# A change to a kernel

A Trainium2 kernel in Tile. Each change is traced through the code before it is run; then its result is given, and at the end why.

## The kernel

This version passes the check below. Parts that the changes do not touch are left out, as marked.

~~~python
from collections import deque
from contextlib import ExitStack
from functools import partial
import concourse.bass as bass
import concourse.tile as tile
from concourse import mybir
from concourse.bass import ds
from concourse.masks import make_identity
from concourse._compat import with_exitstack
F32 = mybir.dt.float32
I32 = mybir.dt.int32
BF16 = mybir.dt.bfloat16
# ... lines 13 to 18 left out
P = 128
D = 64
# ... lines 21 to 27 left out
W = 32
BITS = 5
FAR = 2.0**100
GS = 4
LB = 4
TC = 6
CE = TC * P
HT = TC // 2
HE = HT * P
FB = 4
KB = 4
WB = 8
NW = 8
WT = 2
NP = NW // WT
QUOTA = P // 2 // WT
CELLS = 2 * NW - 1
HALF = NW // 2
GC = 16
ROWS = 8
PICKS = ((8,), (12,), (12,))
# ... lines 49 to 54 stand in the diff
    tc: tile.TileContext,
    x: bass.AP,
    src: bass.AP,
    dst: bass.AP,
    ea: bass.AP,
    Wq: bass.AP,
    bq: bass.AP,
# ... lines 62 to 71 left out
):
    nc = tc.nc
    N = out.shape[0]
    NB = x.shape[0] // P
    NC = dst.shape[0]
    GS = 4
    groups = [(g, min(GS, NB - g)) for g in range(0, NB, GS)]
    J = -(-NC * NB // P)
    const = ctx.enter_context(tc.tile_pool(name="const", bufs=1))
    dram = ctx.enter_context(tc.tile_pool(name="dram", bufs=1, space=bass.MemoryType.DRAM))
    state = ctx.enter_context(tc.tile_pool(name="state", bufs=1))
    psum = ctx.enter_context(tc.tile_pool(name="psum", bufs=2, space=bass.MemoryType.PSUM))
# ... lines 84 to 89 left out
    for i, (w, b) in enumerate(((Wv, bv), (Wk, bk), (Ws, bs))):
# ... lines 91 to 118 left out
    sk = state.tile([P, NB, D], F32, name="sk")
# ... lines 120 to 124 left out
    with tc.tile_pool(name="plan", bufs=1) as plan:
        NK = -(-NC // P)
        rows = plan.tile([P, NK, CH], I32, name="rows")
        first = plan.tile([P, NK], F32, name="first")
        last = plan.tile([P, NK], F32, name="last")
        nc.vector.memset(first, NONE)
        nc.vector.memset(last, -1.0)
        for k in range(NK):
            n = min(P, NC - k * P)
            nc.sync.dma_start(rows[:n, k, :], dst[k * P : k * P + n, :])
            nc.vector.tensor_reduce(first[:n, k : k + 1], rows[:n, k, :], AX.X, ALU.min)
            nc.vector.tensor_reduce(last[:n, k : k + 1], rows[:n, k, :], AX.X, ALU.max)
        nc.vector.tensor_scalar(first, first, -float(P), None, ALU.add)
        base = plan.tile([P, NB], F32, name="base")
        nc.gpsimd.iota(base, pattern=[[P, NB]], base=0, channel_multiplier=0, allow_small_or_imprecise_dtypes=True)
        chunk = plan.tile([P, NK], F32, name="chunk")
        nc.gpsimd.iota(chunk, pattern=[[P, NK]], base=0, channel_multiplier=1, allow_small_or_imprecise_dtypes=True)
# ... lines 142 to 192 left out
        both = plan.tile([P, J, 2], I32, name="both")
# ... lines 194 to 221 left out
    for layer in range(L):
        table = dram.tile([NB * P, 2 * D], F32, name=f"table{layer}")
        with tc.tile_pool(name=f"node{layer}", bufs=2) as work:
# ... lines 225 to 256 left out
        with tc.tile_pool(name=f"ahead{layer}", bufs=1) as ahead, tc.tile_pool(name=f"edge{layer}", bufs=2) as work:
# ... lines 258 to 279 left out
            def attend(pipe, iv, loaded):
                feat, to, _ = loaded
# ... lines 282 to 295 left out
                featT = work.tile([P, CH], F32, name="featT")
# ... lines 297 to 336 left out
        with tc.tile_pool(name=f"post{layer}", bufs=2) as work:
            inv = work.tile([P, NB], F32, name="inv", bufs=1)
            nc.vector.tensor_scalar(inv, meta[:, :, 2], 1.0e-30, None, ALU.max)
            nc.vector.reciprocal(inv, inv)
            for g, n in groups:
# ... lines 342 to 353 left out
                po = ps("g")
# ... lines 355 to 367 left out
    with tc.tile_pool(name="end", bufs=1) as work:
# ... lines 369 to 406 left out
):
    nc = tc.nc
    N = out.shape[0]
    NB = x.shape[0] // P
    tiles = dst.shape[0] * T
    NT = (tiles - 1) // (LB * TC)
    REST = tiles - NT * LB * TC
    assert NT > LEAD[0] and REST <= TC
    NC = NT * LB + 1
    NK = -(-NC // P)
    R = P + 2
# ... lines 418 to 420 left out
    groups = [(g, min(GS, end - g)) for g in range(0, end, GS)] + [(end, NB - end)]
# ... lines 422 to 431 left out
    const = ctx.enter_context(tc.tile_pool(name="const", bufs=1))
    dram = ctx.enter_context(tc.tile_pool(name="dram", bufs=1, space=bass.MemoryType.DRAM))
    state = ctx.enter_context(tc.tile_pool(name="state", bufs=1))
    inputs = ctx.enter_context(tc.tile_pool(name="inputs", bufs=1))
# ... lines 436 to 439 left out
    work = ctx.enter_context(tc.tile_pool(name="work", bufs=2))
    small = ctx.enter_context(tc.tile_pool(name="small", bufs=3))
    gates = ctx.enter_context(tc.tile_pool(name="gates", bufs=4 * LB))
    nodes = ctx.enter_context(tc.tile_pool(name="nodes", bufs=2))
    early = ctx.enter_context(ExitStack())
    sorts = early.enter_context(tc.tile_pool(name="sorts", bufs=2))
    psum = [early.enter_context(tc.tile_pool(name="psum0", bufs=1, space=bass.MemoryType.PSUM))]
    stock = [early.enter_context(tc.tile_pool(name="picks0", bufs=2))]
# ... lines 448 to 454 left out
    U0 = LEAD[0]
    STEP = -(-(N - WB * P) // (NW - 1))
    assert WB * P < 2 * STEP and (NW - 1) * STEP + WB * P <= NB * P
    parts = [inputs.tile([P, 2, HALF * WB, D], F32R, name="parts")]
# ... lines 459 to 477 left out
    def fetch(layer, k):
        c0, m = batches[k]
        feat = feats.tile([P, LB * TC * 2 * D], F32, name="feat")
        if layer or placed(layer, k):
            half = feat[:, LB * TC * D :]
# ... lines 483 to 514 left out
    def indices(layer, k, c):
        i = (k * LB + c) * TC
        if not layer and k < U0:
# ... lines 518 to 523 left out
    def await_turn(layer, k):
        pending.extend((layer, k, c) for c in range(batches[k][1]))
    def release(layer, upto, copy=nc.vector.tensor_copy):
        while pending and pending[0][0] == layer and pending[0][1] * LB + pending[0][2] < upto:
            layer, k, c = pending.pop(0)
            index, i = indices(layer, k, c)
            n = size(k)
            gate = gates.tile([P, TC], I32, name="gate")
            copy(gate[:, :n], index[:, i : i + n])
            gather(layer, k, c, gate, 0)
# ... lines 534 to 536 left out
    nc.gpsimd.iota(count, pattern=[[0, 1]], base=0, channel_multiplier=1, allow_small_or_imprecise_dtypes=True)
    spot = const.tile([P, HT], F32, name="spot")
    nc.gpsimd.iota(
        spot, pattern=[[P, HT]], base=NW * QUOTA, channel_multiplier=1, allow_small_or_imprecise_dtypes=True
    )
    ruler = const.tile([P, HE], FP16, name="ruler")
    nc.gpsimd.iota(ruler, pattern=[[1, HE]], base=0, channel_multiplier=0, allow_small_or_imprecise_dtypes=True)
    rank = const.tile([P, NH], F32, name="rank")
    nc.gpsimd.iota(rank, pattern=[[P, NH]], base=0, channel_multiplier=1, allow_small_or_imprecise_dtypes=True)
    rows = [start[:, k * CE : (k + 1) * CE].bitcast(I32) for k in range(NK)]
    nc.vector.memset(rows[NK - 1], N)
    for k in range(NK):
        n = min(P, NC - k * P)
        whole = min(n, NT * LB - k * P)
        e0 = k * P * CE
        nc.sync.dma_start(rows[k][:whole, :], dst[e0 : e0 + whole * CE].rearrange("(c e) -> c e", e=CE))
        if whole < n:
            e0 += whole * CE
# ... lines 555 to 573 left out
    def rows_of(g, n):
        y = nodes.tile([P, GS, D], F32, name="xr")[:, :n]
        nc.sync.dma_start(y, x[g * P : (g + n) * P, :].rearrange("(j p) d -> p j d", p=P))
        return y
    entered = {g: rows_of(g, n) for g, n in groups[:2]}
# ... lines 579 to 583 left out
    places = dram.tile([NC, BITS + 1, CE], BF16, name="places")
    base = const.tile([1, NC], I32, name="base")
    spare_row = nodes.tile([P, 2, GS, R], F32, name="both", bufs=1).rearrange("p h j c -> p (h j c)")
    assert 5 * NC <= 4 * GS * R and NC <= GS * P
    ends = spare_row[0:1, : 2 * NC].rearrange("o (c two) -> o c two", two=2)
    span = const.tile([P, NK, 2], F32, name="span")
    tables = [dram.tile([(NB + 1) * P, R], F32, name=f"part{h}") for h in range(2)]
    empty = const.tile([P, R], F32, name="empty")
# ... lines 592 to 601 stand in the diff
            nc.vector.memset(bits[:m, BITS, :], 1.0)
            for b in reversed(range(BITS)):
                here = start[:, at] if b == BITS - 1 else place
                nc.vector.tensor_scalar(bits[:m, b, :], here[:m], 2.0**b, None, ALU.is_ge)
                if b:
                    nc.vector.scalar_tensor_tensor(place[:m], bits[:m, b, :], -(2.0**b), here[:m], ALU.mult, ALU.add)
            nc.sync.dma_start(places[k * P : k * P + m, :, i * half : (i + 1) * half], bits[:m])
# ... lines 609 to 619 left out
    code = nodes.tile([P, GS * P], F32, name="qs", bufs=1)[:, : 2 * P]
    nc.vector.memset(code, 0.0)
    for j in range(LB):
        strip = slice(j * W, (j + 1) * W)
        for at in (j * (BITS + 1), P + j * W):
            nc.vector.tensor_copy(code[strip, at : at + BITS + 1], bit[strip, :])
# ... lines 626 to 644 left out
    nc.sync.dma_start(
        ends.rearrange("p c two -> p (c two)"), spans[:NC, :].rearrange("(o c) two -> o (c two)", o=1)
    )
    def mask_out(k):
        n = min(P, NC - k * P)
        nc.vector.tensor_scalar(
            start[:n, k * CE : (k + 1) * CE], rows[k][:n], float(N), span[:n, k, 0:1], ALU.min, ALU.subtract
        )
    eq = const.tile([D, L, P], F32, name="eq")
    be = const.tile([P, L], F32, name="be")
    def widen(i):
# ... lines 656 to 658 left out
        room = nodes.tile([P, GS * P], F32, name="qs", bufs=1)
        e, wqT = room[:D, :P], room[:D, P : P + D]
# ... lines 661 to 668 left out
        nc.tensor.matmul(
            pw[:, P + D + 1 : P + D + 2],
            bqT[:, i : i + 1].to_broadcast([D, P]),
# ... lines 672 to 677 left out
    def judge():
        for _ in range(3):
            yield
        first, last = ends[:, :, 0], ends[:, :, 1]
        odd = nodes.tile([P, GS * P], F32, name="wT", bufs=1)[0:1].bitcast(BF16)[:, : 2 * NC]
        odd = odd.rearrange("o (k c) -> o k c", k=2)
        nc.vector.memset(odd, 0.0)
        limit = spare_row[0:1, 2 * NC :].bitcast(mybir.dt.int16)[:, :NC]
        nc.vector.memset(limit, 0.0)
        for (g, n), c in zip(groups, done):
            if c < NC:
                nc.vector.memset(limit[:, c:], float((g + n) * P))
                yield
        nc.vector.tensor_tensor(odd[:, 0, :], limit, first, ALU.is_gt)
        yield
        nc.vector.memset(limit, float((GS - 1) * P))
        for k in range(2, len(groups) + 1):
            nodes_ready = (groups[k][0] - 1) * P if k < len(groups) else NB * P
            nc.vector.memset(limit[:, LB * k :], float(nodes_ready))
            yield
        nc.vector.tensor_tensor(odd[:, 1, :], first, limit, ALU.is_gt)
        nc.vector.tensor_tensor(odd[:, 0, :], odd[:, 0, :], odd[:, 1, :], ALU.max)
        yield
        nc.vector.scalar_tensor_tensor(odd[:, 1, :], last, -float(W), first, ALU.add, ALU.is_ge)
        nc.vector.tensor_tensor(odd[:, 0, :], odd[:, 0, :], odd[:, 1, :], ALU.max)
        yield
        nc.vector.scalar_tensor_tensor(
            odd[:, 1, : NC - 2], first[:, : NC - 2], float(W), first[:, 2:], ALU.add, ALU.is_gt
        )
        nc.vector.tensor_tensor(odd[:, 0, :], odd[:, 0, :], odd[:, 1, :], ALU.max)
        yield
        nc.vector.tensor_reduce(worst, odd.rearrange("o k c -> o (k c)"), AX.X, ALU.max)
# ... lines 710 to 712 left out
    ROW_ONE, ROW_P, ROW_H, ROW_K = BITS, BITS + 1, BITS + 2, BITS + 3
    NG = -(-NT * LB // GC)
    few = const.tile([1, NW, NG], F32, name="few")
    bound = const.tile([P, CELLS + 1], F32, name="bound")
    left = const.tile([1, CELLS, 2 * GC], BF16, name="left")
# ... lines 718 to 722 left out
    odd = const.tile([P, GC * TC], BF16, name="odd")
    kbs = const.tile([P, NT, NP, LB], mybir.dt.uint8, name="kbs")
    four = const.tile([P, KB], F32, name="four")
    shift = const.tile([P, TC, 2], F32, name="shift")
    stamps = [const.tile([P, LB * TC, W], BF16, name=f"stamp{i}") for i in range(2)]
    def tools():
# ... lines 729 to 732 left out
        second = small.tile([P, 1], F32, name="second", bufs=1)
# ... lines 734 to 739 left out
        nc.vector.memset(odd.rearrange("p (c j s) -> p c j s", j=2, s=TC)[:, :, 1], 1.0)
        nc.vector.memset(bound[:, 0:1], -1.0)
        nc.vector.memset(bound[:, CELLS:], FAR)
        nc.vector.tensor_scalar(bound[:, 1:CELLS:2], ruler[:, 1:NW], float(STEP), None, ALU.mult)
        nc.vector.tensor_scalar(
            bound[:, 2:CELLS:2], ruler[:, : NW - 1], float(STEP), float(WB * P), ALU.mult, ALU.add
        )
        nc.vector.memset(left[:, 0], 0.0)
        at = [ident[:, i::W] for i in range(ROW_K + 1)]
        nc.vector.scalar_tensor_tensor(keyc[:, 0], at[ROW_H], float(P), at[ROW_P], ALU.mult, ALU.add)
        whole = small.tile([P, LB], F32, name="whole", bufs=1)
        nc.vector.scalar_tensor_tensor(whole, at[ROW_H], float(KB), at[ROW_K], ALU.mult, ALU.add)
        nc.vector.scalar_tensor_tensor(pickc[:, 0], whole, float(P), at[ROW_P], ALU.mult, ALU.add)
        nc.vector.tensor_copy(pickc[:, 1], at[ROW_K])
# ... lines 754 to 757 left out
            nc.vector.memset(stamp, 0.0)
            nc.vector.memset(stamp[:, :, ROW_ONE], 1.0)
    marks = {}
    def mark(g):
        c0 = g * GC
        m = min(GC, NT * LB - c0)
        n = m * TC
        H = 2 * m
        k, r0 = c0 // P, c0 % P
        S = src_b[:, c0 * TC : c0 * TC + n]
        misc = sorts.tile([P, ROWS, GC * TC], BF16, name="misc")[:, :, :n]
        pos = sorts.tile([P, GC * TC], F32, name="pos")[:, :n]
        room = sorts.tile([P, NW + 2, GC * TC], F32, name="spare", bufs=1)
        spare = room[:, :, :n]
        wide = room[:, :NW].rearrange("p r c -> p (r c)")
        past = wide.bitcast(BF16).rearrange("p (q i h) -> p q i h", q=2 * NW, i=HT)[:, :, :, :H]
        ranks = wide.bitcast(FP16).rearrange("p (i q h) -> p i q h", q=2 * NW, i=HT)[:, :, :, :H]
        kinds = sorts.tile([P, CELLS, HT, 2 * GC], BF16, name="kinds", bufs=1)[:, :, :, :H]
        flags = sorts.tile([P, 4, GC * TC], BF16, name="flags", bufs=1)
        adds = flags.rearrange("p r (i h) -> p r i h", i=HT)[:, :, :, :H]
        sofar = small.tile([1, NW, 2 * GC], F32, name="sofar", bufs=1)[:, :, :H]
        by = "p (h i) -> p h i"
        across = "p (h i) -> p i h"
        r, u, v = spare[:, NW], spare[:, NW + 1], spare[:, 0]
        nc.vector.tensor_tensor(
            past,
            S.rearrange(across, i=HT).unsqueeze(1).to_broadcast([P, CELLS + 1, HT, H]),
            bound.unsqueeze(2).unsqueeze(3).to_broadcast([P, CELLS + 1, HT, H]),
            ALU.is_ge,
        )
        yield
        nc.vector.tensor_tensor(kinds, past[:, :CELLS], past[:, 1:], ALU.subtract)
        yield
        nc.vector.tensor_tensor(adds, past[:, 1:NW:2], past[:, NW + 1 :: 2], ALU.add)
        yield
        nc.vector.tensor_tensor(adds[:, :2], adds[:, :2], adds[:, 2:], ALU.add)
        yield
        nc.vector.tensor_tensor(u.rearrange(across, i=HT), adds[:, 0], adds[:, 1], ALU.add)
        total = ps("a")[0:1, : CELLS * H].rearrange("o (q h) -> o q h", q=CELLS)
        for j in range(HT):
            nc.tensor.matmul(total, ones[:, 0:1], kinds[:, :, j], start=(j == 0), stop=(j == HT - 1))
        tally = room[0:1, : CELLS * 2 * GC // (GC * TC)].rearrange("o r c -> o (r c)")[:, : CELLS * H]
        tally = tally.rearrange("o (q h) -> o q h", q=CELLS)
        nc.scalar.copy(tally, total)
        over = left[:, :, :H]
        yield
        yield
        for w in range(NW):
            nc.vector.scalar_tensor_tensor(
                sofar[:, w], tally[:, 2 * w], -float(QUOTA), over[:, 2 * w], ALU.add, ALU.add
            )
            yield
            if w < NW - 1:
                nc.vector.scalar_tensor_tensor(
                    over[:, 2 * w + 2], sofar[:, w], 0.0, tally[:, 2 * w + 1], ALU.min, ALU.add
                )
                yield
        nc.vector.tensor_scalar(over[:, 1:CELLS:2], sofar[:, : NW - 1], 0.0, None, ALU.min)
        yield
        nc.vector.tensor_reduce(few[:, : NW - 1, g], over[:, 2:CELLS:2], AX.X, ALU.min)
        nc.vector.tensor_reduce(few[:, NW - 1 :, g], sofar[:, NW - 1 :], AX.X, ALU.min)
        yield
        for i in range(HT):
            before = ps("a")[:, : CELLS * H].rearrange("p (q h) -> p q h", q=CELLS)
# ... lines 822 to 825 left out
            nc.vector.tensor_tensor(ranks[:, i, :CELLS], before, kinds[:, :, i], ALU.mult)
            yield
        nc.vector.tensor_tensor(
            ranks[:, :, : NW - 1], ranks[:, :, : NW - 1], ranks[:, :, NW:CELLS], ALU.add
        )
        yield
        nc.vector.tensor_tensor(ranks[:, :, :4], ranks[:, :, :4], ranks[:, :, 4:NW], ALU.add)
# ... lines 833 to 850 left out
        nc.vector.tensor_tensor(
            pos.rearrange(by, i=HT), spot.unsqueeze(1).to_broadcast([P, H, HT]), taken, ALU.subtract
        )
        nc.vector.scalar_tensor_tensor(r, u, float(QUOTA), r, ALU.mult, ALU.add)
        which, turned = spare[:, 2].bitcast(I32), spare[:, 3]
# ... lines 856 to 859 left out
        nc.vector.tensor_scalar(turned, which, -2.0 * QUOTA, float(QUOTA), ALU.mult, ALU.add)
        yield
        nc.vector.tensor_tensor(turned, turned, odd[:, :n], ALU.mult)
        yield
        nc.vector.tensor_tensor(r, r, turned, ALU.add)
# ... lines 865 to 867 left out
        nc.vector.copy_predicated(pos, wide.bitcast(I32), r)
# ... lines 869 to 875 left out
        nc.scalar.copy(misc[:, ROW_P - 1], whole[1])
# ... lines 877 to 879 left out
        nc.scalar.copy(misc[:, ROW_H - 1], other[0])
        yield
        nc.vector.tensor_scalar(other[1], whole[0], shift_by, KB - 1, ALU.logical_shift_right, ALU.bitwise_and)
        nc.scalar.copy(misc[:, ROW_K - 1], other[1])
# ... lines 884 to 886 left out
        place = pn[:, : TC * wide].rearrange("p (t c) -> p c t", t=TC)[:, r0 - w0 : r0 - w0 + m]
        for t in range(TC):
# ... lines 889 to 907 left out
    class Part:
        def __init__(self, move, h, i):
            self.move, self.h, self.i = move, h, i
        def load(self):
            h = self.h
            self.raw = sorts.tile([P, 2, HT * D], F32, name="raw", bufs=4)
            e0 = (self.move.c0 + 2 * self.i) * CE
            mine = ea[e0 : e0 + 2 * CE].rearrange("(c h t p) d -> h p c t d", c=2, h=2, p=P)[h]
            for c in range(2):
                nc.sync.dma_start(self.raw[:, c].rearrange("p (t d) -> p t d", d=D), mine[:, c])
        def prepare(self, stage):
            def upper(whole):
                return whole.bitcast(BF16)[:, :, 1::2]
            if stage == 0:
                self.rest = sorts.tile([P, 2, HT * D], F32, name="rest", bufs=2)
                nc.vector.tensor_tensor(self.rest, self.raw, upper(self.raw), ALU.subtract)
            elif stage == 1:
                end = sorts.tile([P, 2, HT * D], BF16, name="end", bufs=2)
                nc.vector.tensor_tensor(end, self.rest, upper(self.rest), ALU.subtract)
                self.thirds = upper(self.raw), upper(self.rest), end
    class Move:
        def __init__(self, k, n):
            self.k, self.c0 = k, k * LB
            self.eT = [None, None]
            self.stamp = stamps[n % 2]
            self.hits = {}
            self.parts = [Part(self, h, i) for h in range(2) for i in range(2)]
        def impress(self):
            misc, self.pos = marks[self.c0 // GC]
            self.at = (self.c0 % GC) * TC
            spots = slice(self.at, self.at + LB * TC)
            nc.scalar.copy(self.stamp[:, :, :BITS], misc[:, :BITS, spots].rearrange("p r c -> p c r"))
            nc.scalar.copy(
                self.stamp[:, :, ROW_P : ROW_K + 1], misc[:, BITS:, spots].rearrange("p r c -> p c r")
            )
        def hit(self, h, c, t):
            hit = sorts.tile([P, HE], BF16, name="hit", bufs=15)
            at = self.at + c * TC + h * HT + t
            nc.vector.tensor_scalar(hit, ruler, self.pos[:, at : at + 1], None, ALU.is_equal)
            self.hits[h, c, t] = hit
        def products(self, h, i):
            if i:
                pm = self.pm = ps("m")
                for t in range(HT):
                    for c in range(LB):
                        nc.tensor.matmul(
                            pm[c * W : (c + 1) * W, :HE],
                            self.stamp[:, c * TC + h * HT + t, :],
# ... lines 956 to 960 left out
            for t in range(HT):
                for part in range(3):
                    for j in range(2):
                        nc.tensor.matmul(
                            px[j * D : (j + 1) * D, :HE],
                            self.parts[2 * h + i].thirds[part][:, j, t * D : (t + 1) * D],
# ... lines 967 to 970 left out
        def drain(self, h, i):
            def halves(t):
                return t.rearrange("p (t h e) -> p t h e", h=2, e=QUOTA)[:, :, h]
            def spread(t):
                return t[:, :HE].rearrange("p (t e) -> p t e", e=QUOTA)
            if i:
                if not h:
                    self.to = sorts.tile([P, CE], BF16, name="to", bufs=1)
                nc.scalar.copy(halves(self.to), spread(self.pm))
            if not h:
                self.eT[i] = sorts.tile([P, CE], F32, name="eT")
            nc.scalar.copy(halves(self.eT[i]), spread(self.px))
            if h:
                c = self.c0 + 2 * i
                nc.scalar.dma_start(eaS[c : c + 2].rearrange("c d e -> (c d) e"), self.eT[i])
        def across(self, i, h):
            pn = ps("a")
            for t in range(HT):
                at = (h * HT + t) * P
                nc.tensor.transpose(pn[:, t * P : (t + 1) * P], self.eT[i][:, at : at + P], ident)
            there = slice(h * HT, (h + 1) * HT)
            if placed(0, self.k):
# ... lines 993 to 999 stand in the diff
            if not placed(0, self.k):
                nc.scalar.dma_start(
                    kept.rearrange("p (j t d) -> p j t d", j=2, d=D)[:, :, there],
                    eN.rearrange("p (j t d) -> p j t d", j=2, d=D),
                )
            elif h:
                nc.scalar.dma_start(kept, eN)
        def shade(self, h):
            if not h:
                self.mask = tos.tile([P, CE], BF16, name="mask", bufs=1)
            pm = ps("m")
            cols = slice(h * HE, (h + 1) * HE)
            nc.tensor.matmul(pm[:, :HE], codeW, self.to[:, cols], start=True, stop=True)
            nc.scalar.copy(self.mask[:, cols], pm[:, :HE])
            if h:
                nc.scalar.dma_start(maskS[self.k], self.mask)
        def index(self):
            k = self.k
            n = NP
            pi = ps("g")[:, : TC * 3 * LB].rearrange("p (t v c) -> p t v c", t=TC, v=3)
# ... lines 1020 to 1023 left out
            for t in range(TC):
# ... lines 1025 to 1031 left out
            mine = src_b[:, k * LB * TC : (k + 1) * LB * TC]
            nc.vector.tensor_tensor(
                mine.rearrange("p (c j t) -> p t c j", j=2, t=TC),
                pi[:, :, 0].rearrange("p t (c j) -> p t c j", j=2),
                shift.unsqueeze(2).to_broadcast([P, TC, LB // 2, 2]),
# ... lines 1037 to 1042 left out
            key = small.tile([LB, n, P], FP16, name="key", bufs=1)
# ... lines 1044 to 1048 left out
                self.index()
            elif (h, i) == (0, 0):
                self.shade(t - 1)
            if (h, i, t) in ACROSS:
                self.across(*ACROSS[h, i, t])
                if ACROSS[h, i, t] == (1, 1):
                    crossed.add(self.k)
# ... lines 1056 to 1063 stand in the diff
            g = move.c0 // GC
            if g not in [a for a, _ in marked]:
                marked.append((g, move))
        todo = [part for move in moves for part in move.parts]
        steps = [(part, t) for part in todo for t in range(HT)]
        for part in todo[:4]:
            part.load()
        tools()
        yield
        yield from mark(marked.pop(0)[0])
        for stage in range(2):
            todo[0].prepare(stage)
        moves[0].impress()
        def hit(s, j):
            part, t = steps[s]
            part.move.hit(part.h, 2 * part.i + j, t)
        for s in range(2):
            for j in range(2):
                hit(s, j)
        opened.append(True)
# ... lines 1084 to 1090 stand in the diff
            for s in range(n * 4 * HT, (n + 1) * 4 * HT):
                part, t = steps[s]
                if part is move.parts[3] and not t and n + 1 < len(moves):
                    for _ in marking if moves[n + 1].c0 // GC not in marks else ():
                        pass
                    moves[n + 1].impress()
                for j in range(2):
# ... lines 1098 to 1104 stand in the diff
                if n:
                    moves[n - 1].put(part.h, part.i, t)
                if t == 1:
                    move.drain(part.h, part.i)
                q = s // HT
                if q + 1 < len(todo):
                    todo[q + 1].prepare(t)
# ... lines 1112 to 1114 left out
                next(marking, None)
                yield
        for part in moves[-1].parts:
            for t in range(HT):
                moves[-1].put(part.h, part.i, t)
        opened.append(True)
        yield
        least = small.tile([1, 1], F32, name="least", bufs=1)
        nc.vector.tensor_reduce(least, few.rearrange("o q g -> o (q g)"), AX.X, ALU.min)
        nc.vector.tensor_scalar(least, least, 0.0, None, ALU.is_lt)
        nc.vector.tensor_tensor(worst, worst, least, ALU.max)
        nc.vector.tensor_copy(irregular, worst)
    woven = deque()
    def weave(n=1):
        while n and woven:
            woven.popleft()[1]()
# ... lines 1131 to 1150 stand in the diff
        if held and (len(held) > 1 or not lacking):
            split(*held.pop(0))
        if not lacking:
            return
        w = lacking[0]
        if all((layer - 1, g) in written for g, _ in groups if g * P < w * STEP + WB * P):
            lacking.pop(0)
            y = start[:, w % SLOTS * WB * D :][:, : WB * D].rearrange("p (j d) -> p j d", d=D)
            nc.sync.dma_start(y, range_of(layer, w))
            held.append((w, y))
    class Picker:
        def __init__(self, layer):
            self.layer = layer
            self.room = 4 if layer else 2
            self.plan = {k: depth(picked(layer, k)) for k in range(len(batches)) if picked(layer, k)}
            self.todo = [(k, t) for k in self.plan for t in range(self.plan[k][0])]
            self.free = list(range(self.room))
# ... lines 1168 to 1171 left out
            self.late = []
            self.ready = set(keys)
        def aim(self):
            while self.free and self.todo and (self.layer, self.todo[0][0]) in self.ready:
                k, t = self.todo.pop(0)
                n = 2 * sum(t < most for most in self.plan[k]) * P
                if k not in self.which:
                    m = NP * LB
                    which = small.tile([P, m, KB], F32, name="which", bufs=2)
                    nc.vector.tensor_tensor(
                        which,
                        kbs[:, k].rearrange("p v c -> p (v c)").unsqueeze(2).to_broadcast([P, m, KB]),
                        four[:, :KB].unsqueeze(1).to_broadcast([P, m, KB]),
# ... lines 1185 to 1187 left out
                at = self.free.pop(0)
                hot = stock[0].tile([P, NH, LB * P], F32R, name=f"hot{at}", bufs=1)[:, :, :n]
                first = t * LB * P
                for h in range(NH):
                    nc.vector.tensor_scalar(
                        hot[:, h], keys[self.layer, k][:, first : first + n], rank[:, h : h + 1], None, ALU.is_equal
                    )
                self.hots[k, t] = at, hot
        def swap(self, left=0):
            while len(self.swaps) > left:
# ... lines 1198 to 1203 left out
        def evacuate(self):
            if not self.late:
                return
            k, pair, t, m, px, which = self.late.pop()
# ... lines 1208 to 1210 left out
            def choose(b):
# ... lines 1212 to 1214 left out
                nc.vector.copy_predicated(
                    found,
                    which[:, :, :, b].bitcast(I32).unsqueeze(3).to_broadcast([P, 2, m, D]),
                    px[:, :, :, b],
                )
                if b == KB - 1 and t + m == self.plan[k][pair]:
                    self.swaps.append((k, pair, t + m))
            woven.extend((pair, partial(choose, b)) for b in range(KB))
            if self.layer or len(opened) > 1:
# ... lines 1224 to 1228 left out
        def picks(self, k):
            room = 2 if self.layer else 1
            return [
                (pair, t, min(room, most - t))
                for pair, most in enumerate(self.plan.get(k, ()))
                for t in range(0, most, room)
            ]
        def batch(self, k):
            for pair, t0, m in self.picks(k):
# ... lines 1238 to 1243 left out
                for t in range(t0, t0 + m):
                    at, hot = self.hots[k, t]
# ... lines 1246 to 1267 left out
    def late():
        for g, n in groups + [(NB, 1)]:
            for h in range(2):
                nc.scalar.dma_start(
                    tables[h][g * P : (g + n) * P, :].rearrange("(b p) c -> p b c", p=P),
                    empty.unsqueeze(1).to_broadcast([P, n, R]),
                )
            if g == 0:
                nc.scalar.dma_start(ve[:D], Wv.rearrange("l i o -> i l o"))
                nc.scalar.dma_start(ve[D:P], We.rearrange("l i o -> i l o"))
                nc.scalar.dma_start(bvb, bv.partition_broadcast(P))
                nc.scalar.dma_start(gb[:, :, 0, :], gamma.partition_broadcast(P))
                nc.scalar.dma_start(gb[:, :, 1, :], beta.partition_broadcast(P))
            elif g // GS < L:
                widen(g // GS)
            yield
        for k in range(1, NK):
            mask_out(k)
            yield
        yield from locate(NK - 1, NC - (NK - 1) * P)
    def project(layer, g, n, y):
# ... lines 1289 to 1291 left out
        xT = nodes.tile([D, GS * P], F32, name="xT", bufs=1)
# ... lines 1293 to 1296 left out
        qs = nodes.tile([P, GS * P], F32, name="qs", bufs=1)
        nc.scalar.activation(qs[:, : n * P], pe[:, : n * P], AF.Identity, bias=be[:, layer : layer + 1])
        if layer:
            yield
        nc.sync.dma_start(qq[layer][:, g * P : (g + n) * P], qs[:, : n * P])
# ... lines 1302 to 1305 left out
        skip = nodes.tile([P, GS, D + 1], F32, name="skip", bufs=1)[:, :n]
        nc.vector.tensor_tensor(skip, pk, sb[:, layer : layer + 1, :].to_broadcast([P, n, D + 1]), ALU.add)
        yield
        nc.sync.dma_start(skS[layer][:, g : g + n, :], skip)
    def begin(g, n):
        y = entered.get(g)
        if y is None:
            y = rows_of(g, n)
            yield
        yield from project(0, g, n, y)
    def norm(t, n, i, more=False):
        stat = small.tile([P, GS, nc.vector.BN_STATS_DIM], F32, name="stat")
        mv = small.tile([P, GS, nc.vector.BN_AGGR_DIM], F32, name="mv")
# ... lines 1319 to 1323 left out
        dev = small.tile([P, GS], F32, name="dev")[:, :n]
# ... lines 1325 to 1333 left out
        if i is not None:
            for k, op in ((0, ALU.mult), (1, ALU.add)):
                weave()
                nc.vector.tensor_tensor(t, t, gb[:, i, k : k + 1, :].to_broadcast([P, n, D]), op)
    def finish(layer, g, n):
        at_end = g + n == NB
        sk = nodes.tile([P, GS, D + 1], F32, name="sk", bufs=1)[:, :n]
        nc.sync.dma_start(sk, skS[layer][:, g : g + n, :])
        xr = rows_of(g, n) if layer == L - 1 else None
        both = nodes.tile([P, 2, GS, R], F32, name="both", bufs=1)
        for h in range(2):
            nc.sync.dma_start(
                both[:, h, :n, :],
# ... lines 1347 to 1349 left out
        if not at_end and g + 2 * GS > NB:
            for _ in range(3):
                yield
        mm = small.tile([P, 2, GS], F32, name="mm")[:, :, :n]
        qb = sk[:, :, D].unsqueeze(1).to_broadcast([P, 2, n])
        nc.vector.tensor_tensor(mm, qb, both[:, :, :n, P], ALU.subtract)
        weave()
        top = small.tile([P, GS], F32, name="top")[:, :n]
        nc.vector.tensor_tensor(top, mm[:, 0], mm[:, 1], ALU.max)
        weave()
        nc.vector.tensor_tensor(mm, mm, top.unsqueeze(1).to_broadcast([P, 2, n]), ALU.subtract)
        nc.scalar.activation(mm, mm, AF.Exp)
# ... lines 1362 to 1370 stand in the diff
        yield
        pt = ps("a")
        for j in range(n):
            nc.tensor.transpose(pt[:, j * P : (j + 1) * P], w[:, 0, j, :], ident)
        wT = nodes.tile([P, GS * P], F32, name="wT", bufs=1)
        nc.scalar.copy(wT[:, : n * P], pt[:, : n * P])
        el = small.tile([P, 2, GS], F32, name="el")[:, :, :n]
        nc.vector.tensor_tensor(el, mm, both[:, :, :n, P + 1], ALU.mult)
        inv = small.tile([P, GS], F32, name="inv")
        has = small.tile([P, GS], F32, name="has")[:, :n]
        weave()
        nc.vector.tensor_tensor(has, el[:, 0], el[:, 1], ALU.add)
        weave()
        nc.vector.tensor_scalar(inv[:, :n], has, 1.0e-30, None, ALU.max)
        weave()
# ... lines 1386 to 1407 stand in the diff
        weave()
        if layer < L - 1:
            yield from norm(y, n, layer, not at_end and g + 2 * GS > NB)
            if not at_end:
                yield
            nc.sync.dma_start(
                xts[layer + 1][g * P : (g + n) * P, :].rearrange("(j p) d -> p j d", p=P), y
# ... lines 1415 to 1419 left out
        top = small.tile([P, GS], F32, name="high")[:, :n]
        nc.vector.tensor_reduce(top, y, AX.X, ALU.max)
        nc.vector.tensor_tensor(y, y, top.unsqueeze(2).to_broadcast([P, n, D]), ALU.subtract)
# ... lines 1423 to 1428 left out
        lse = small.tile([P, GS], F32, name="lse")
# ... lines 1430 to 1442 left out
    active = []
    ending = []
    written = set()
    def advance(those=None):
        those = active if those is None else those
        for g in list(those):
            if next(g, those) is those:
                those.remove(g)
    class Unit:
        def __init__(self, layer, c, m):
# ... lines 1453 to 1457 left out
            self.halves = [slice(0, HE), slice(HE, self.cols)]
# ... lines 1459 to 1461 left out
        def shade(self):
            if self.placed:
                self.mask = tos.tile([P, CE], BF16, name="shade")
                nc.sync.dma_start(self.mask, maskS[self.k])
        def cover(self):
            n = self.m * (BITS + 1)
            self.mask = tos.tile([P, CE], BF16, name="shade")
# ... lines 1469 to 1478 left out
        def ask(self):
            self.b = []
            for j in range(self.m):
                b = nc.values_load(
                    base[0:1, self.c + j : self.c + j + 1],
# ... lines 1484 to 1486 left out
                    skip_runtime_bounds_check_because="the least of a chunk's nodes, NB*128 at most",
                )
                self.b.append(b)
# ... lines 1490 to 1498 left out
        def more(self):
# ... lines 1500 to 1502 left out
            if self.layer and j == LB - 1:
                self.featT.append(stock[0].tile([P, CE], F32, name="fourth", bufs=2))
            else:
                self.featT.append(work.tile([P, CE], F32, name="featT", bufs=6))
            if not self.plain:
                self.turned(j, True)
        def turned(self, j, back):
            kept = eaS[self.c + j, :, : self.cols]
            here = self.featT[j][D:, : self.cols]
# ... lines 1512 to 1515 left out
        def turn(self, j):
# ... lines 1517 to 1528 left out
            assert 2 * n == self.tiles
# ... lines 1530 to 1545 left out
        def most(self, h):
# ... lines 1547 to 1549 left out
            if h and self.plain and self.k >= NT:
                self.turned(0, False)
            if not h:
                self.part = work.tile([P, R], F32, name="part", bufs=3)
                self.prob = work.tile([P, CE], F32, name="prob", bufs=1)
                self.top = small.tile([P, 2], F32, name="most")
# ... lines 1556 to 1579 left out
        def weights(self, h):
# ... lines 1581 to 1583 left out
            for t in range(m):
                at = (t0 + t) * P
                nc.tensor.transpose(p_t[:, t, :n], self.prob[:n, at : at + P], ident[:n, :n])
            if not h:
                self.probT = work.tile([P, TC, P], F32, name="probT", bufs=1)
# ... lines 1589 to 1603 left out
        def store(self, half=None):
            for j in range(self.m):
                if half is not None and j // 2 != half:
                    continue
                nc.sync.dma_start(
                    tables[(self.c + j) % 2][ds(self.b[j], W), :], self.part[j * W : (j + 1) * W, :]
                )
    widen(0)
# ... lines 1612 to 1636 stand in the diff
    def ask(layer, u):
        if u < NU:
            chunks[layer, u] = Unit(layer, *units[u])
            chunks[layer, u].ask()
    rooms = [(0, k) for k in range(2, FB)]
    def serve():
        while rooms:
# ... lines 1644 to 1655 left out
    def room(layer, k):
        rooms.append((layer, k))
        serve()
    def move(n):
        for _ in range(n):
            next(sorting, None)
            serve()
    keys = {}
    def decode(layer, k):
        n = picked(layer, k) if k < NT else 0
        if n and (layer, k) not in keys and (layer or k in moved):
            room = max(PICKS[layer]) * P
            keys[layer, k] = stock[0].tile([P, room], FP16, name="keys")
# ... lines 1669 to 1672 left out
    class Line:
        def __init__(self, layer):
            self.layer = layer
            self.todo = list(zip(done, groups))
# ... lines 1677 to 1683 left out
        def refill(self, u):
            if u >= 0:
                room(self.layer, u + FB)
# ... lines 1687 to 1707 left out
        def store(self):
# ... lines 1709 to 1712 left out
            while self.todo and self.todo[0][0] <= ended:
                ending.append(finish(self.layer, *self.todo.pop(0)[1]))
    def step(n=1):
        for _ in range(n):
            advance()
    current = [0]
    def close_up(n=1):
        step(n)
        for _ in range(n):
            advance(ending)
# ... lines 1723 to 1728 left out
    for layer in range(L):
        line = Line(layer)
        def free(u, j):
            lead = 2 * LB if not layer else min(2 * LB, LB + u)
            release(layer, u * LB + j + (0 if not layer else 1) + lead, nc.scalar.copy)
        if not layer:
            picker = Picker(layer)
        for u in range(NU - 2):
# ... lines 1737 to 1745 stand in the diff
                active.append(waiting.pop(0))
            for j in range(LB):
                picker.quarter = j
                if j == 2 and not layer:
                    line.weights(u - 1, 0)
                this.turn(j)
                if j == 0:
# ... lines 1753 to 1765 left out
                if layer:
                    for i in range(max(b - a, 1)):
                        next(picking, None)
# ... lines 1769 to 1774 left out
                if not layer:
                    move(1)
# ... lines 1777 to 1779 left out
                    move(pace - pace // 2 - 1)
                    if j == 0:
                        line.most(u - 1, 0)
                    for _ in range(b - a):
                        next(picking, None)
                    move(pace // 2)
# ... lines 1786 to 1805 left out
            assert next(picking, None) is None
            if any(not pair for _, pair, *_ in picker.swaps) or any(not pair for pair, _ in woven):
# ... lines 1808 to 1814 left out
        for _ in sorting:
            pass
        serve()
        assert not picker.todo and not picker.hots
        if more:
            current[0] = layer
            lacking.extend(range(WT * max(depth(max(PICKS[layer + 1])))))
            if not layer:
                early.close()
                psum.append(ctx.enter_context(tc.tile_pool(name="psum", bufs=1, space=bass.MemoryType.PSUM)))
                bank_of.update({"g": "p", "node": "a", "s1": "p", "w0": "s"})
                stock[0] = ctx.enter_context(tc.tile_pool(name="picks", bufs=2))
                parts.append(stock[0].tile([P, 2, HALF * WB, D], F32R, name="parts", bufs=1))
# ... lines 1828 to 1906 left out
def kernel_body(tc: tile.TileContext, *args):
    nc = tc.nc
    with tc.tile_pool(name="flag", bufs=1) as pool:
# ... lines 1910 to 1916 left out
def kernel(**inputs):
# ... lines 1918 to 1921 left out
    N, E = x.shape[0], src.shape[0]
    NP, NC = -(-N // P) * P, -(-E // CH)
# ... lines 1924 to 1936 left out
    args = [nc.dram_tensor(n, a.shape, mybir.dt.from_np(a.dtype), kind="ExternalInput").ap() for n, a in arrays.items()]
    args.append(nc.dram_tensor("out_0", (N, D), F32, kind="ExternalOutput").ap())
# ... lines 1939 to 1942 left out
~~~

## The check

Each version is built for the chip and then run in the instruction-level simulator with its race detector on. The run must end, and the outputs must be finite and agree with the reference within bounds. A version can fail by a data race, a semaphore race, a deadlock, NaN or inf, wrong values, a read of memory that it has not written, or a refusal by the build. The simulator fills memory that was never written with NaN and refuses most reads of bytes that still belong to an earlier tile. Tile gives a tile its slot at its first write; tiles of one tag take their slots in the order in which the code first writes them, while other ready work may be reordered; a deadlock over slots is found when the kernel is built.

## Change 1, to the kernel above

~~~diff
--- before.py
+++ after.py
@@ -49,6 +49,8 @@
 LEAD = (3, 0, 0)
 NH = WB // KB
 AHEAD = 3
+LATER = (1, 4, 8)
+SPREAD = 9
 @with_exitstack
 def general_path(
     ctx: ExitStack,
@@ -592,10 +594,13 @@
     qq = [dram.tile([P, (NB + 1) * P], F32, name=f"qq{i}") for i in range(L)]
     eps = const.tile([P, 1], F32, name="eps")
     def locate(k, m):
-        half = HE // 2
-        for i in range(4):
+        half = HE // 4 if k else HE // 2
+        for i in range(CE // half):
             at = slice(k * CE + i * half, k * CE + (i + 1) * half)
-            room = nodes.tile([P, 2, GS, P], F32, name="w", bufs=1).rearrange("p h j c -> p (h j c)")
+            if k:
+                room = sorts.tile([P, HE], F32, name="turned", bufs=3)
+            else:
+                room = sorts.tile([P, CE], F32, name="eT")
             place = room[:, :half]
             bits = room[:, half : half + (BITS + 1) * half // 2].bitcast(BF16)
             bits = bits.rearrange("p (b e) -> p b e", b=BITS + 1)
@@ -993,7 +998,7 @@
                 eN = filled[self.k][:, 2 * i * TC * D : 2 * (i + 1) * TC * D]
                 here = eN.rearrange("p (j t d) -> p t j d", j=2, d=D)[:, there]
             else:
-                eN = nodes.tile([P, GS * P], F32, name="qs", bufs=1)[:, :HE]
+                eN = sorts.tile([P, HE], F32, name="turned", bufs=3)
                 here = eN.rearrange("p (j t d) -> p t j d", j=2, d=D)
             nc.scalar.copy(here, pn[:, :HE].rearrange("p (t j d) -> p t j d", j=2, d=D))
             kept = eaP[self.k, :, 2 * i * TC * D : 2 * (i + 1) * TC * D]
@@ -1056,8 +1061,10 @@
     opened = []
     ACROSS = {(0, 0, 0): (0, 0), (0, 0, 1): (0, 1), (0, 1, 0): (1, 0), (0, 1, 1): (1, 1)}
     def sorter():
-        ks = [U0, 0, 1, U0 + 1, 2, U0 + 2] + list(range(U0 + 3, NT))
-        assert U0 == 3
+        ks = list(range(U0, NT))
+        for k, at in enumerate(LATER):
+            ks.insert(at, k)
+        assert U0 == len(LATER) and LATER[0]
         moves = [Move(k, n) for n, k in enumerate(ks)]
         marked = []
         for move in moves:
@@ -1084,7 +1091,7 @@
         yield
         marking = iter(())
         for n, move in enumerate(moves):
-            if marked and (n + AHEAD >= len(moves) or moves[n + AHEAD] is marked[0][1]):
+            if marked and (n + AHEAD >= len(moves) or marked[0][1] in moves[: n + AHEAD + 1]):
                 for _ in marking:
                     pass
                 marking = mark(marked.pop(0)[0])
@@ -1098,7 +1105,7 @@
                     if s + 2 < len(steps):
                         hit(s + 2, j)
                     weave()
-                    if not j:
+                    if not j or n < 2:
                         next(marking, None)
                 if t == 1:
                     move.products(part.h, part.i)
@@ -1131,20 +1138,21 @@
             n -= 1
     held = []
     lacking = []
-    def split(w, y):
-        at = w % HALF * WB
-        here = parts[w // HALF][:, :, at : at + WB]
+    def split(w, y, first=0):
+        at = w % HALF * WB + first
+        here = parts[w // HALF][:, :, at : at + y.shape[1]]
         nc.scalar.copy(here[:, 0], y)
         nc.vector.tensor_tensor(here[:, 1], y, here[:, 0], ALU.subtract)
     def range_of(layer, w):
         return xts[layer][w * STEP : w * STEP + WB * P, :].rearrange("(j p) d -> p j d", p=P)
     def divide():
         for w in range(HALF):
-            y = nodes.tile([P, 2, GS, P], F32, name="w", bufs=1)
-            y = y.rearrange("p h j c -> p (h j c)").rearrange("p (j d) -> p j d", d=D)[:, :WB]
-            nc.sync.dma_start(y, range_of(0, w))
+            ys = [nodes.tile([P, GS, D], F32, name="y") for _ in range(WB // GS)]
+            for i, y in enumerate(ys):
+                nc.sync.dma_start(y, range_of(0, w)[:, i * GS : (i + 1) * GS])
             yield
-            split(w, y)
+            for i, y in enumerate(ys):
+                split(w, y, i * GS)
             yield
     SLOTS = NK * CE // (WB * D)
     def reload(layer):
@@ -1362,9 +1370,9 @@
         if at_end and layer < L - 1:
             nc.scalar.preload_act_table(AF.Sqrt)
         yield
-        w = nodes.tile([P, 2, GS, P], F32, name="w", bufs=1)
+        w = both[:, :, :, :P]
         nc.vector.tensor_tensor(
-            w[:, :, :n, :], both[:, :, :n, :P], mm.unsqueeze(3).to_broadcast([P, 2, n, P]), ALU.mult
+            w[:, :, :n], w[:, :, :n], mm.unsqueeze(3).to_broadcast([P, 2, n, P]), ALU.mult
         )
         weave()
         nc.vector.tensor_tensor(w[:, 0, :n], w[:, 0, :n], w[:, 1, :n], ALU.add)
@@ -1386,22 +1394,21 @@
         nc.vector.reciprocal(inv[:, :n], inv[:, :n])
         weave()
         nc.vector.tensor_tensor(has, has, inv[:, :n], ALU.mult)
-        vb = nodes.tile([P, GS, D], F32, name="vb", bufs=1)[:, :n]
+        y = nodes.tile([P, GS, D], F32, name="y")[:, :n]
         nc.vector.tensor_tensor(
-            vb,
+            y,
             bvb[:, layer : layer + 1, :].to_broadcast([P, n, D]),
             has.unsqueeze(2).to_broadcast([P, n, D]),
             ALU.mult,
         )
-        nc.vector.tensor_tensor(vb, vb, sk[:, :, :D], ALU.add)
+        nc.vector.tensor_tensor(y, y, sk[:, :, :D], ALU.add)
         yield
         po = ps("node")[:, : n * D].rearrange("p (j d) -> p j d", d=D)
         for j in range(n):
             nc.tensor.matmul(po[:, j, :], wT[:, j * P : (j + 1) * P], ve[:, layer, :], start=True, stop=True)
-        y = nodes.tile([P, GS, D], F32, name="y")[:, :n]
         for j in range(n):
             nc.vector.scalar_tensor_tensor(
-                y[:, j, :], po[:, j, :], inv[:, j : j + 1], vb[:, j, :], ALU.mult, ALU.add
+                y[:, j, :], po[:, j, :], inv[:, j : j + 1], y[:, j, :], ALU.mult, ALU.add
             )
         weave()
         nc.vector.tensor_scalar(y, y, 0.0, None, ALU.max)
@@ -1612,25 +1619,37 @@
     first = begin(*groups[0])
     next(first)
     mask_out(0)
+    sorting = sorter()
+    next(sorting)
     rest = locate(0, U0 * LB)
-    next(rest)
-    release(0, LB + 1)
-    next(first, None)
-    next(rest)
-    release(0, LB + 2)
-    for _ in first:
+    def opening():
+        next(rest)
+        release(0, LB + 1)
+        yield
+        next(first, None)
+        yield
+        next(rest)
+        release(0, LB + 2)
+        yield
+        for _ in first:
+            yield
+        for _ in rest:
+            yield
+        release(0, LB + 3)
+        yield
+        nc.vector.tensor_copy(base, ends[:, :, 0])
+        release(0, 2 * LB)
+        yield
+        active.extend((begin(*groups[1]), divide(), late(), judge()))
+        advance()
+    starting = opening()
+    while not opened:
+        next(sorting)
+        next(starting, None)
+        next(sorting)
+        next(sorting)
+    for _ in starting:
         pass
-    for _ in rest:
-        pass
-    release(0, LB + 3)
-    nc.vector.tensor_copy(base, ends[:, :, 0])
-    release(0, 2 * LB)
-    active.append(begin(*groups[1]))
-    active.append(divide())
-    active.append(late())
-    active.append(judge())
-    advance()
-    sorting = sorter()
     waiting = [begin(g, n) for g, n in groups[2:]]
     chunks = {}
     NU = len(units)
@@ -1737,9 +1756,7 @@
             this = chunks[layer, u]
             picking = picker.batch(u + 1)
             n = len(picker.picks(u + 1))
-            pace = 0 if layer else 6 if u < 3 else 3
-            while not opened:
-                move(1)
+            pace = 0 if layer else 4 if u < SPREAD else 3
             line.sums(u - 2)
             line.products(u - 1, 0)
             if waiting:
~~~

### Trace

1. Hunks, in diff order.
   - Constants `LATER = (1, 4, 8)` and `SPREAD = 9`.
   - `locate`: scratch moves from `nodes` tag "w" to `sorts` tags "eT" (k = 0) and "turned" (k > 0, bufs=3), with a smaller `half` for k > 0.
   - `across`: `eN` moves from "qs" to "turned".
   - `sorter`: the order `ks` is rebuilt from `LATER`, and the start test for `mark` changes from an identity to membership in a prefix.
   - `next(marking, None)` is called for both j while n < 2.
   - `split` and `divide`: two "y" tiles of GS blocks replace one "w" tile.
   - `finish`: `w` becomes a view of `both`, and `vb` merges into `y`.
   - Opening: `sorter()` is created earlier and interleaved with `opening()`; the `while not opened` loop leaves the layer loop; `pace` changes.

2. `locate` sizes. HE = 3·128 = 384 and CE = 768. For k = 0, half = 192, so place takes 192 words and bits take 6·192/2 = 576, together 768 = CE. For k > 0, half = 96, and 96 + 288 = 384 = HE. The trips are `CE // half` = 4 and 8, and both cover 768 columns. `bits[:m, BITS, :]` is set to 1.0 and the other rows are written by the `is_ge` line before the DMA. Both rooms fit exactly.

3. `across`. `eN` is [P, 384], as the old slice `[:, :HE]` was. For one (i, h) the copy writes all 384 columns, and the `not placed` branch sends that half. Does `elif h: nc.scalar.dma_start(kept, eN)` see this tile? That branch needs `placed`, where `eN` is the `filled` slice. Closed.

4. The order `ks`, by hand. It starts as [3,4,5,6,7,8,9,…].
   - insert(1, 0): [3,0,4,5,6,7,8,…].
   - insert(4, 1): [3,0,4,5,1,6,7,8,9,…].
   - insert(8, 2): [3,0,4,5,1,6,7,8,2,9,…].

   A move's group is `c0 // GC` with c0 = 4k and GC = 16, so k // 4. By position the groups are 0,0,1,1,0,1,1,2,0,2,… Position 7 is k = 8, group 2. Position 8 is k = 2, group 0. The old order was [3,0,1,4,2,5,6,7,8,…], where group 0 ended at position 4 and group 2 began at position 8.

5. Start of the marks. `marked` holds (0, position 0), (1, position 2), (2, position 7) and so on. Group 0 is run before the loop. At n = 0, `moves[:4]` contains position 2, so `mark(1)` starts; the old equality test would have missed it, so that edit is needed. At n = 4, `moves[:8]` contains position 7, so `mark(2)` starts. At n = 6, before `moves[7].impress()`, the loop `for _ in marking` would drain what is left of it.

6. Slots of the marks. In `mark`, `misc = sorts.tile(..., name="misc")` and `pos = sorts.tile([P, GC * TC], F32, name="pos")` give no `bufs`, and the pool is `tile_pool(name="sorts", bufs=2)`. Each tag therefore has two slots: group 0 takes one, group 1 the other, and group 2 must take group 0's after its release.

7. Who still reads group 0's `pos`? `impress` does `misc, self.pos = marks[self.c0 // GC]`, and `hit` reads `self.pos[:, at : at + 1]` in `tensor_scalar(hit, ruler, ...)`. The move at position 8 (k = 2, chunks 8 to 11) is in group 0, with `self.at = (8 % 16) * 6 = 48`. Its hits read group 0's `pos` in code that comes after all of `mark(2)`. A tile's release depends on all of its accessors, so group 2's first write to `pos` waits for those hits. The line that stores into `marks` is left out; the unpacking in `impress` and the names in `mark` show the pair (misc, pos).

8. Could the scheduler run position 8's hits ahead of `mark(2)`? They write `sorts.tile([P, HE], BF16, name="hit", bufs=15)`. Tiles of one tag are first written in code order. `steps` lists all of position 7's parts before position 8's, so hits 4·3·2 = 24 of position 7 precede the first hit of position 8. Each of position 7's hits reads `pos` of group 2 as its scalar operand.

   The cycle is:
   - position 7's first hit waits for group 2's `pos` to be written;
   - that write waits for the release of group 0's `pos`;
   - that release waits for position 8's hits;
   - those hits come after position 7's hits in tag "hit".

   Fifteen buffers do not help, because position 8's tiles are later in order and 24 exceeds 15 as well.

9. Is `misc` caught too? `impress` for position 8 writes `stamps[0]`, which needs position 6's products finished. `misc` alone likely need not lock. `pos` does so regardless.

10. Does the cycle need a size? It needs k = 8 to exist, so NT ≥ 9, with groups of 4 batches. NT's value depends on inputs that are left out. `late` walks `range(1, NK)` and locates slab `NK - 1` separately from `locate(0, U0 * LB)`, which makes sense for NC above 128, hence NT of 32 or more. `SPREAD = 9` and the position 8 in `LATER` also presume more batches than that. With NT ≤ 8 there would be no group 2 and no cycle; that looks unlikely.

11. The opening loop. `next(sorting)` runs the loads and `tools()` before `opening()`. After `opened.append(True)` comes a yield, so at most two further sorter steps fall in the same trip; the earliest `drain` is at t == 1 of a part. "eT" tiles from `locate(0)` are each used and released without needing a later sorter tile, so those two slots rotate. Closed.

12. `divide` and `split`. `y.shape[1]` is GS = 4, and `at = w % HALF * WB + first` gives offsets 0 and 4 of 8. `range_of(0, w)[:, 0:4]` and `[:, 4:8]` cover WB. Two "y" slots serve two tiles, freed by `split`. Closed.

13. `finish`. `w = both[:, :, :, :P]` is scaled in place. The `mm` subtraction reads column P and `el` reads column P + 1, neither of which is overwritten. The transposes read `w[:, 0, j, :]`, contiguous in 128 elements. `y` is fully written by `tensor_tensor` before the in-place `scalar_tensor_tensor`, whose input and output use the same addresses, with one PSUM input. Closed.

14. Weighing. The buffer moves in `locate`, `across`, `divide` and `finish` close. The new order places k = 2 after the first batch of group 2 while `pos` has two slots, and the "hit" order closes the cycle of step 8 on every schedule. The build's slot allocation should meet this before anything is simulated. The forecast is a deadlock over slots; what remains open is NT and the left-out store into `marks`.

Verdict before the run: it deadlocks (chance of passing: 10 in 100).

### Result

The version deadlocked.

~~~text
DeadlockException: Deadlock detected!
Tile pos_2456 (needed by I-3163, InstTensorTensor from kernel.py::856) is waiting for a slot of tag 'pos' (without tag= or offset=, a tile's tag is its name) of pool 'sorts' (bufs=2); all of that tag's slots are held by pos_380, pos_716.
Tile featT_3242 (needed by I-3243, InstDMACopy from kernel.py::1520) is waiting for a slot of tag 'featT' (without tag= or offset=, a tile's tag is its name) of pool 'work' (bufs=6); all of that tag's slots are held by featT_2272, featT_2418, featT_2593, featT_2741, featT_2851, featT_3051.
If the tiles on a line above must be live at the same time, raise bufs= for their tag or give some of them another tag.
  line 1956, in kernel: with tile.TileContext(nc) as tc:
~~~

## Trying a fix

Step 8 found it: pos_2456 is group 2's, I-3163 its first write (before's line 851), pos_380 and pos_716 groups 0 and 1; featT_3242 likely waits downstream. Batch 2 must precede batch 8, and group 0's pos outlast group 2's first write; batch 8's delay is paced.

~~~diff
--- before.py
+++ after.py
@@ -50,6 +50,6 @@
 NH = WB // KB
 AHEAD = 3
-LATER = (1, 4, 8)
-SPREAD = 9
+LATER = (1, 4, 7)
+SPREAD = 7
 @with_exitstack
 def general_path(
@@ -772,5 +772,5 @@
         S = src_b[:, c0 * TC : c0 * TC + n]
         misc = sorts.tile([P, ROWS, GC * TC], BF16, name="misc")[:, :, :n]
-        pos = sorts.tile([P, GC * TC], F32, name="pos")[:, :n]
+        pos = sorts.tile([P, GC * TC], F32, name="pos", bufs=3)[:, :n]
         room = sorts.tile([P, NW + 2, GC * TC], F32, name="spare", bufs=1)
         spare = room[:, :, :n]
@@ -1757,5 +1757,5 @@
             picking = picker.batch(u + 1)
             n = len(picker.picks(u + 1))
-            pace = 0 if layer else 4 if u < SPREAD else 3
+            pace = 0 if layer else 5 if 3 < u < 6 else 4 if u < SPREAD else 3
             line.sums(u - 2)
             line.products(u - 1, 0)
~~~

Group 2 gets a free pos slot, and position 7's impress needs only position 5's products, so misc can rotate. The slot costs 384 bytes per partition; the change had freed 512. Batch 8 moves one position later; pace 5 at units 4 and 5 puts 104 steps before unit 6, against 96, and unit 9 still has 144 before it. The left-out timing of decode and other shared tags remain the risk. Chance of passing: 70 in 100.

The patched version passed the check.

The pass confirms that the build now finds a slot for every tile; the patched version was not run on a chip. It cures the fault and keeps batch 2 late, at position 7 instead of 8; the pace hunk guesses at left-out lines, and no hunk ran alone. "Batch 2 must precede batch 8" is unproven: a third `misc` slot might serve. "Needs only position 5's products" leaves out that `impress` also reads group 0's `misc`, which is written before the loop.

## Why change 1 failed

Step 8 accounts for one of the two slots only. The other is group 1's. `mark(2)` starts at n = 4 and is drained in n = 6 at the latest, before the code issues the hits of position 6's last step, and those read group 1's `pos`. Batch 2's hits, at position 8, read group 0's later still. In code order all three groups are live at group 2's first write, against the pool's `bufs=2`.

The deciding rules are Tile's: a slot is taken at first write and released after the last access, and one tag's tiles are first written in code order. Which chain stops group 1's last hits runs through left-out lines.

In the order before the change, 3,0,1,4,2,5,6,7,8, group 0 ended at position 4, and `mark(2)` began at n = 5. That protected these lines. `name="pos", bufs=3` gives the third group its slot.

On a chip. The build stops while the instructions are being ordered, so no program exists and nothing reaches a chip.

The trace in hindsight. Steps 4, 7 and 8 decided it: the order of `ks`, the late readers of group 0 and the "hit" order. Recounted, the positions, the offset 48 and the 24 hits hold.

Step 6 is false in "group 2 must take group 0's after its release": any slot of the tag would serve, group 1's too. The same slip leaves step 7's "group 2's first write to `pos` waits for those hits", step 8's "that write waits for the release of group 0's `pos`", step 9's "`pos` does so regardless" and step 14's "on every schedule" unproved as they stand. Missing was a check of when group 1's slot comes free. The try took over step 8 with the same gap.

Step 10 left NT open; a third pos tile in the message likely settles that group 2 exists. The store into `marks` remained a left-out line. Step 9 on `misc` stays untested, since the patched version moves batch 2 ahead of batch 8.

To carry over. When a change reorders work that reads tiles kept per group, list for each group the first write and last read in the new order, and count how many groups are live at each first write against that tag's bufs, every holder included. A count above bufs deadlocks only where no holder's remaining reads can run before that write, so check each holder for what keeps its reads behind it.
